# A change to a kernel

A Trainium2 kernel in Tile for eight cores. Each change is traced through the code before it is run; then its result is given, and at the end why.

## The inputs

From the reference program:

~~~python
kernel_name = 'mk_cond_resid_d2_seqx_r4_6558fc'
~~~

The reference program's inputs, by name, type and shape, before any split over the cores:

~~~text
x: bfloat16 [2, 1024, 256]
cond_256: bfloat16 [2, 64]
L0_cond_q_right: bfloat16 [4, 64]
L0_cond_spectral_gate: bfloat16 [1, 1, 1, 64]
L1_cond_Wq: bfloat16 [256, 256]
L1_cond_Wk: bfloat16 [256, 256]
L1_cond_Wv: bfloat16 [256, 256]
L1_cond_Wo: bfloat16 [256, 256]
L1_cond_g1w: bfloat16 [256, 64]
L1_cond_g1b: bfloat16 [256]
L1_cond_b1w: bfloat16 [256, 64]
L1_cond_b1b: bfloat16 [256]
L1_cond_g2w: bfloat16 [256, 64]
L1_cond_g2b: bfloat16 [256]
L1_cond_b2w: bfloat16 [256, 64]
L1_cond_b2b: bfloat16 [256]
L1_cond_gate_w: bfloat16 [1024, 256]
L1_cond_hid_w: bfloat16 [1024, 256]
L1_cond_out_w: bfloat16 [256, 1024]
~~~

## The kernel

This version passes the check below.

~~~python
import ml_dtypes
import numpy as np
from contextlib import ExitStack
import concourse.bass as bass
from concourse import mybir
from concourse.libnrt import PhysicalAddress
from concourse.replica_groups import get_dma_mask_from_physical, logical_to_physical_core_id
BF = mybir.dt.bfloat16
F32 = mybir.dt.float32
I32 = mybir.dt.int32
ACT = mybir.ActivationFunctionType
OP = mybir.AluOpType
AX = mybir.AxisListType
ET = mybir.EngineType
D_LO, D_HI = 1e-20, 1e30
def input_shard_spec():
    own = ("core_b", "hbm")
    return {
        "x": ("core_a", own, None),
        "L1_cond_gate_w": (own, None),
        "L1_cond_hid_w": (own, None),
        "L1_cond_out_w": (None, own),
    }
C_ID, C_DG, C_EYE, C_MSK, C_SEL = 0, 128, 192, 200, 208
N_SEL = 32
C_END = C_SEL + 2 * N_SEL
def _const_table():
    ls = np.array([[0, -1, -1, -1], [1, 0, -1, 1], [1, 1, 0, -1], [1, -1, 1, 0]], np.float32)
    rx = np.zeros((4, 4, 4), np.float32)
    rx[0] = np.eye(4)
    rx[1] = [[0, -1, 0, 0], [1, 0, 0, 0], [0, 0, 0, 1], [0, 0, -1, 0]]
    rx[2] = [[0, 0, -1, 0], [0, 0, 0, -1], [1, 0, 0, 0], [0, 1, 0, 0]]
    rx[3] = [[0, 0, 0, -1], [0, 0, 1, 0], [0, -1, 0, 0], [1, 0, 0, 0]]
    rx[1:] *= -1.0
    tab = np.zeros((128, C_END), np.float32)
    tab[:, C_ID:C_ID + 128] = np.eye(128)
    eye = np.eye(4)
    for p in range(128):
        jj = p // 64
        tab[p, C_DG + p % 64] = 1.0
        for i in range(4):
            for jt in range(2):
                tab[p, C_EYE + i * 2 + jt] = eye[i, 2 * jt + jj]
        tab[p, C_MSK + p // 16] = 0.25
    for jj in range(2):
        s = tab[:, C_SEL + jj * N_SEL:]
        s[0, 0:16] = eye.reshape(16)
        s[1, 0:16] = ls.reshape(16)
        for i in range(4):
            for jt in range(2):
                s[2 + i, 16 + jt * 4:20 + jt * 4] = rx[i].T[2 * jt + jj]
        s[0, 24] = s[1, 25] = 1.0
        for i in range(4):
            s[2 + i, 28 + i] = 1.0
    return tab
def kernel(tc, ins, outs):
    nc = tc.nc
    x = ins["x"].rearrange("b t d -> (b t) d")
    out = outs[0].rearrange("b t d -> (b t) d")
    W = lambda n: ins["L1_cond_" + n]
    table = nc.inline_tensor(_const_table().astype(ml_dtypes.bfloat16), name="const_table")
    pe, a, v, g, sp = nc.tensor, nc.scalar, nc.vector, nc.gpsimd, nc.sync
    with ExitStack() as es:
        cp = es.enter_context(tc.tile_pool(name="cp", bufs=1))
        wk = es.enter_context(tc.tile_pool(name="wk", bufs=2))
        pp = es.enter_context(tc.tile_pool(name="pp", bufs=7))
        ps = es.enter_context(tc.tile_pool(name="ps", bufs=1, space=bass.MemoryType.PSUM))
        ct = lambda shape, dt, name: cp.tile(shape, dt, name=name)
        wt_ = lambda shape, dt, name: wk.tile(shape, dt, tag=name, name=name)
        ntile = [0]
        def bank(b, nb=1):
            ntile[0] += 1
            return ps.tile([128, 512 * nb], F32, name=f"ps{ntile[0]}", offset=b * 2048)
        landA = ct([128, 8, 256], BF, "landA")
        landB = ct([128, 8, 258], BF, "landB")
        landR = ct([128, 8, 256], BF, "landR")
        v.memset(landB[:, :, 256:257], 1.0)
        KR = ct([128, 3, 512], BF, "KR")
        VR = ct([128, 3, 544], BF, "VR")
        FR = ct([128, 3, 1536], BF, "FR")
        cc = es.enter_context(tc.collective(replica_groups=[list(range(8))],
                                            shared_outs=[landA[:], landB[:], landR[:], KR[:], VR[:], FR[:]], sems=5))
        kvsem, fsem, semA, semB, semR = cc.sems
        main = tc.manual_schedule(engines={ET.PE, ET.Activation, ET.DVE, ET.Pool, ET.SP})
        main.__enter__()
        qn = ct([6, 64], BF, "qn")
        gt = ct([1, 64], BF, "gt")
        tab = ct([128, C_END], BF, "tab")
        xs = ct([128, 2, 256], BF, "xs")
        gw = ct([128, 4, 2, 64], BF, "gw")
        gb = ct([128, 4, 2], BF, "gb")
        tb = ct([128, 64], BF, "tb")
        wn = {n: ct([128, 2, 256], BF, n) for n in ["Wq", "Wk", "Wv", "Wo", "gate_w", "hid_w", "out_w"]}
        qp = lambda n: W(n).rearrange("(q p) d -> p q d", p=128)
        qb = lambda n: W(n).rearrange("(q p) -> p q", p=128)
        sp.dma_start(out=tab[:], in_=table[:, :])
        a.dma_start(out=qn[0:2], in_=ins["cond_256"][:, :])
        sp.dma_start(out=qn[2:6], in_=ins["L0_cond_q_right"][:, :])
        a.dma_start(out=gt[:], in_=ins["L0_cond_spectral_gate"].rearrange("a b c d -> (a b c) d"))
        a.dma_start(out=wn["Wv"][:], in_=qp("Wv"))
        a.preload_act_table_set("natural_log_exp_and_others")
        sp.dma_start(out=xs[:], in_=x.rearrange("(q p) d -> p q d", p=128))
        for i, n in enumerate(["g1", "b1"]):
            g.dma_start(out=gw[:, i], in_=qp(n + "w"))
        sp.dma_start(out=wn["Wq"][:], in_=qp("Wq"))
        sp.dma_start(out=wn["Wk"][:], in_=qp("Wk"))
        bat = sp.snap(sp.partition_id() // 4)
        sp.dma_start(out=tb[:], in_=ins["cond_256"][bass.ds(bat, 1), :].partition_broadcast(128))
        for i, n in enumerate(["g1", "b1"]):
            sp.dma_start(out=gb[:, i], in_=qb(n + "b"))
        for n in ["gate_w", "hid_w", "out_w", "Wo"]:
            sp.dma_start(out=wn[n][:], in_=qp(n))
        for i, n in ((2, "g2"), (3, "b2")):
            sp.dma_start(out=gw[:, i], in_=qp(n + "w"))
            sp.dma_start(out=gb[:, i], in_=qb(n + "b"))
        ident = tab[:, C_ID:C_ID + 128]
        jk = ct([128, 512], BF, "jk")
        VA = ct([128, 544], BF, "VA")
        VAv = VA[:].rearrange("p (k h d) -> p k h d", k=2, h=16)
        v.memset(jk[:], 0.0)
        jones = ct([128, 128], BF, "jones")
        v.memset(jones[:], 1.0)
        mean = ct([128, 128], BF, "mean")
        v.memset(mean[:], 1.0 / 256)
        mhalf = ct([128, 1], F32, "mhalf")
        v.memset(mhalf[:], -0.5)
        v.memset(VAv[:, :, :, 16:17], 1.0)
        epsn = ct([128, 1], F32, "epsn")
        epsq = ct([128, 1], F32, "epsq")
        v.memset(epsn[:], 1e-6)
        v.memset(epsq[:], 1e-8)
        def warm(k, tile, n=512):
            for _ in range(k):
                pe.matmul(tile[:, 0:n], jk[:, 0:128], jk[:, 0:n], start=True, stop=True)
        oJ = bank(7)
        warm(4, oJ)
        mf = ct([128, 8], F32, "mf")
        g.tensor_copy(mf[:], tab[:, C_MSK:C_MSK + 8])
        tq = bank(0)
        for jj in range(2):
            r = slice(64 * jj, 64 * jj + 64)
            pe.matmul(tq[r, 0:N_SEL], qn[:], tab[0:6, C_SEL + jj * N_SEL:C_SEL + (jj + 1) * N_SEL],
                      start=True, stop=True)
        tg = bank(1)
        for jj in range(2):
            r = slice(64 * jj, 64 * jj + 64)
            pe.matmul(tg[r, 0:1], gt[:], jones[0:1, 0:1], start=True, stop=True)
        qs = ct([128, N_SEL], F32, "qs")
        v.tensor_copy(qs[:], tq[:, 0:N_SEL])
        sq = ct([128, 2, 4], F32, "sq")
        q8 = qs[:, 24:32].rearrange("p (a b) -> p a b", a=2)
        v.tensor_mul(sq[:], q8, q8)
        nn = ct([128, 2], F32, "nn")
        lnn = ct([128, 2], F32, "lnn")
        lns = ct([128, 1], F32, "lns")
        rs = ct([128, 1], F32, "rs")
        prod = ct([128, 4, 2, 4], F32, "prod")
        Lb = qs[:, 0:16].rearrange("p (i o k) -> p i o k", i=4, o=1).broadcast_to([128, 4, 2, 4])
        Rb = qs[:, 16:24].rearrange("p (o j k) -> p o j k", o=1, j=2).broadcast_to([128, 4, 2, 4])
        M8 = ct([128, 8], F32, "M8")
        v.tensor_reduce(nn[:], sq[:], AX.X, OP.add)
        a.activation(lnn[:], nn[:], ACT.Ln, bias=epsq[:], accum_out=lns[:])
        a.activation(rs[:], lns[:], ACT.Exp, scale=-0.5)
        v.tensor_tensor(prod[:], Lb, Rb, OP.mult)
        v.tensor_reduce(M8[:].rearrange("p (i j) -> p i j", i=4), prod[:], AX.X, OP.add)
        v.tensor_scalar(M8[:], M8[:], tg[:, 0:1], None, OP.mult)
        M = ct([128, 4, 2], BF, "M")
        v.scalar_tensor_tensor(M[:].rearrange("p i j -> p (i j)"), M8[:], rs[:], tab[:, C_EYE:C_EYE + 8],
                               OP.mult, OP.add)
        A = ct([128, 2, 256], BF, "A")
        A2 = ct([128, 2, 256], BF, "A2")
        dg = tab[:, C_DG:C_DG + 64].rearrange("p (o c) -> p o c", o=1).broadcast_to([128, 4, 64])
        for jt in range(2):
            v.tensor_tensor(A[:, jt].rearrange("p (i c) -> p i c", i=4), dg,
                            M[:, :, jt:jt + 1].broadcast_to([128, 4, 64]), OP.mult)
        gains, gprods, bbs = [], [], []
        def gain_products(s):
            gp = ct([128, 4, 64], F32, f"gprod{s}")
            g.tensor_tensor(gp[:], gw[:, 2 * s:2 * s + 2].rearrange("p a q d -> p (a q) d"),
                            tb[:].rearrange("p (o d) -> p o d", o=1).broadcast_to([128, 4, 64]), OP.mult)
            gprods.append(gp)
        def gain_sums(s):
            gs = ct([128, 4], F32, f"gs{s}")
            v.tensor_reduce(gs[:], gprods[s][:], AX.X, OP.add)
            v.tensor_tensor(gs[:], gs[:], gb[:, 2 * s:2 * s + 2].rearrange("p a q -> p (a q)"), OP.add)
            gains.append(gs)
        gain_products(0)
        def transpose4(src, t16):
            for i in range(2):
                for q in range(2):
                    pe.transpose(t16[:, i * 256 + q * 128:i * 256 + q * 128 + 128],
                                 src[:, q, i * 128:(i + 1) * 128], ident)
        flat = lambda t: t.rearrange("p a b -> p (a b)")
        xT = ct([128, 2, 256], BF, "xT")
        wt = {n: ct([128, 2, 256], BF, n + "T") for n in ["Wq", "Wk", "Wv", "Wo"]}
        FW = ct([128, 3, 512], BF, "FW")
        t = bank(2)[:].bitcast(BF)
        transpose4(xs, t)
        a.copy(flat(xT[:]), t[:, 0:512])
        tqk = bank(3)[:].bitcast(BF)
        transpose4(wn["Wq"], tqk)
        KT = ct([128, 2, 256], BF, "KT")
        Qs = ct([128, 2, 2, 128], BF, "Qs")
        QP = ct([128, 2, 2, 8, 128], BF, "QP")
        xn = ct([128, 2, 256], BF, "xn")
        tsl = [slice(q * 128, (q + 1) * 128) for q in range(2)]
        x1T = [bank(4 + q)[:, 0:256] for q in range(2)]
        tv16 = bank(6)[:].bitcast(BF)
        def mean_square(dst, sqs):
            for i in range(2):
                pe.matmul(dst, mean[:], sqs[:, i * 128:(i + 1) * 128], start=i == 0, stop=i == 1)
        def ln_exp(src, eps, name):
            ln = wt_([128, 128], F32, "ln")
            inv = wt_([128, 128], F32, name)
            a.activation(ln[:], src, ACT.Ln, bias=eps)
            a.activation(inv[:], ln[:], ACT.Exp, scale=-0.5)
            return inv
        for q in range(2):
            for c in range(2):
                for i in range(2):
                    pe.matmul(x1T[q][:, c * 128:(c + 1) * 128], A[:, i, c * 128:(c + 1) * 128], xT[:, i, tsl[q]],
                              start=i == 0, stop=i == 1)
            if q == 0:
                transpose4(wn["Wk"], tqk[:, 512:1024])
        sqs = [wt_([128, 256], BF, "sqs") for q in range(2)]
        for q in range(2):
            a.activation(sqs[q][:], x1T[q], ACT.Square)
        v.tensor_copy(flat(wt["Wq"][:]), tqk[:, 0:512])
        v.tensor_copy(flat(wt["Wk"][:]), tqk[:, 512:1024])
        gain_sums(0)
        bbb = ct([128, 2, 128], BF, "bbb")
        for i in range(2):
            v.tensor_scalar(bbb[:, i], jones[:], gains[0][:, 2 + i:3 + i], None, OP.mult)
        ms = [bank(0)[:, 0:128], bank(1)[:, 0:128]]
        t7 = bank(7)
        mean_square(ms[0], sqs[0])
        mean_square(ms[1], sqs[1])
        inv1 = [ln_exp(ms[q], epsn[:], "inv") for q in range(2)]
        transpose4(wn["Wv"], tv16)
        warm(3, t7, 256)
        a.copy(flat(wt["Wv"][:]), tv16[:, 0:512])
        def own_xn(q):
            for i in range(2):
                v.scalar_tensor_tensor(xn[:, i, tsl[q]], x1T[q][:, i * 128:(i + 1) * 128], gains[0][:, i:i + 1],
                                       inv1[q][:], OP.mult, OP.mult)
        pr = {}
        def bias_proj(nm, c, dst):
            for i in range(2):
                pe.matmul(dst, wt[nm][:, i, c * 128:(c + 1) * 128], bbb[:, i], start=i == 0, stop=False)
        def own_proj(q, nm, c, dst):
            for i in range(2):
                pe.matmul(dst, wt[nm][:, i, c * 128:(c + 1) * 128], xn[:, i, tsl[q]], start=False, stop=i == 1)
        def q_masks(lt, c, hs, eng):
            for h in hs:
                if eng is a:
                    a.activation(QP[:, lt, c, h], Qs[:, lt, c], ACT.Copy, scale=mf[:, h:h + 1])
                else:
                    eng.tensor_scalar(QP[:, lt, c, h], Qs[:, lt, c], tab[:, C_MSK + h:C_MSK + h + 1], None, OP.mult)
        def own_v(q, t):
            for i in range(2):
                pe.matmul(t[:, 0:256], bbb[:, i], wt["Wv"][:, i], start=i == 0, stop=False)
            for i in range(2):
                pe.matmul(t[:, 0:256], xn[:, i, tsl[q]], wt["Wv"][:, i], start=False, stop=i == 1)
        def own_v_out():
            v.tensor_copy(VAv[:, :, :, 0:16], vb[:].rearrange("p (k h d) -> p k h d", k=2, h=16))
        def keys(slot, c, kt):
            if slot == 0:
                return KT[:, c, kt * 128:(kt + 1) * 128]
            return KR[:, slot - 1, c * 256 + kt * 128:c * 256 + kt * 128 + 128]
        def vals(slot, kt, h):
            if slot == 0:
                return VAv[:, kt, h, :]
            return VR[:, slot - 1, kt * 272 + h * 17:kt * 272 + h * 17 + 17]
        def fw(n, s):
            j = ("gate_w", "hid_w", "out_w").index(n)
            return (FW[:, j] if s == 0 else FR[:, s - 1, j * 512:(j + 1) * 512]).rearrange("p (i m) -> p i m", i=2)
        own = [[(0, kt, 0, 0, hf) for kt in range(2) for hf in range(2)] +
               [(0, kt, 0, 1, hf) for hf in range(2) for kt in range(2)],
               [(0, kt, 1, c, hf) for c in range(2) for kt in range(2) for hf in range(2)]]
        rem = [[(s, kt, lt, c, hf) for s in range(1, 4) for kt in range(2) for c in range(2) for hf in range(2)]
               for lt in range(2)]
        EARLY = 6
        units = own[0] + own[1][:EARLY] + rem[0] + own[1][EARLY:] + rem[1]
        sizes = [1, 1, 2, 2, 2] + [3] * 18 + [2]
        tiles, k = [], 0
        for w in sizes:
            tiles.append(units[k:k + w])
            k += w
        n = len(tiles)
        St, Pt, O, ndone = {}, {}, {}, {0: 0, 1: 0}
        tile_of = {u: (i, j) for i, us in enumerate(tiles) for j, u in enumerate(us)}
        def scores(i):
            S = St[i] = bank(3 * (i % 2), len(tiles[i]))
            for j, (s, kt, lt, c, hf) in enumerate(tiles[i]):
                pe.matmul(S[:, j * 512:(j + 1) * 512], keys(s, c, kt),
                          QP[:, lt, c, hf * 4:hf * 4 + 4].rearrange("p h l -> p (h l)"), start=True, stop=True)
        def probs(i):
            w = len(tiles[i]) * 512
            P = Pt[i] = pp.tile([128, 1536], BF, tag="P", name="P")
            a.activation(P[:, 0:w], St.pop(i)[:, 0:w], ACT.Exp)
        def weighted(us):
            for u in us:
                s, kt, lt, c, hf = u
                i, j = tile_of[u]
                if lt not in O:
                    O[lt] = bank(6 + lt)
                for hh in range(4):
                    h = c * 8 + hf * 4 + hh
                    pe.matmul(O[lt][:, h * 17:(h + 1) * 17], Pt[i][:, j * 512 + hh * 128:j * 512 + hh * 128 + 128],
                              vals(s, kt, h), start=ndone[lt] == 0, stop=ndone[lt] == 127)
                    ndone[lt] += 1
        twt = {}
        def weight_tr(nm, t16):
            twt[nm] = t16
            transpose4(wn[nm], t16)
        def weight_out(nm):
            dst = flat(wt["Wo"][:]) if nm == "Wo" else FW[:, ("gate_w", "hid_w", "out_w").index(nm)]
            v.tensor_copy(dst, twt[nm][:, 0:512])
        def arms(engines):
            for arm in tc.SwitchCoreId(engines, n=512):
                r = arm.logical % 8
                yield arm, r, lambda d: logical_to_physical_core_id(
                    (arm.logical - r + d) % 128, arm.node_id_4, trn_type="TRN2")
        def send_to_batch(pairs, sem):
            for arm, r, phys in arms([ET.Pool]):
                for s in range(1, 4):
                    dst = phys(r // 4 * 4 + (r + s) % 4)
                    pa = PhysicalAddress.from_phys(dst, node_id=arm.node_id_4)
                    mask = get_dma_mask_from_physical(arm.pa.phys, dst)
                    for src, land_ in pairs:
                        cc.remote_dma(land_[:, 3 - s], src, remote_sem=sem, pid=pa.pnc, routing_id=pa.rid,
                                      dma_engine_mask=mask)
        OT = ct([128, 2, 256], BF, "OT")
        xn2 = ct([128, 2, 256], BF, "xn2")
        act = ct([128, 8, 256], BF, "act")
        resA, resB = landA[:, 0], landB[:, 0]
        okt = ct([128, 2, 16], BF, "okt")
        k4 = lambda t: t.rearrange("p (k l) -> p k l", k=4)
        class Tail:
            def __init__(self, lt):
                self.lt = lt
                self.ls = slice(lt * 128, (lt + 1) * 128)
                self.hv, self.e = {}, {}
            def norm(self):
                Ov = self.Ov = O[self.lt][:, 0:272].rearrange("p (h d) -> p h d", h=16)
                rec = wt_([128, 16, 1], F32, "rec")
                v.reciprocal(rec[:], Ov[:, :, 16:17])
                On = self.On = wt_([128, 256], BF, "On")
                v.tensor_tensor(On[:].rearrange("p (h d) -> p h d", h=16), Ov[:, :, 0:16],
                                rec[:].broadcast_to([128, 16, 16]), OP.mult)
            def check(self):
                ok = wt_([128, 16, 1], F32, "ok")
                v.tensor_scalar(ok[:], self.Ov[:, :, 16:17], D_LO, None, OP.is_ge)
                v.scalar_tensor_tensor(okt[:, self.lt].rearrange("p (h o) -> p h o", o=1),
                                       self.Ov[:, :, 16:17], D_HI, ok[:], OP.is_le, OP.mult)
            def tr(self, b):
                t16 = bank(b)[:].bitcast(BF)
                for i in range(2):
                    pe.transpose(t16[:, i * 128:(i + 1) * 128], self.On[:, i * 128:(i + 1) * 128], ident)
                v.tensor_copy(OT[:, :, self.ls], t16[:, 0:256].rearrange("p (i l) -> p i l", i=2))
            def h0(self, b):
                self.h = bank(b)[:, 0:256]
                for c in range(2):
                    for i in range(2):
                        pe.matmul(self.h[:, c * 128:(c + 1) * 128], A[:, i, c * 128:(c + 1) * 128],
                                  xT[:, i, self.ls], start=c == 0 and i == 0, stop=False)
            def h1(self):
                for c in range(2):
                    for i in range(2):
                        pe.matmul(self.h[:, c * 128:(c + 1) * 128], wt["Wo"][:, i, c * 128:(c + 1) * 128],
                                  OT[:, i, self.ls], start=False, stop=c == 1 and i == 1)
            def square_act(self):
                self.sq = wt_([128, 256], BF, "sqs")
                a.activation(self.sq[:], self.h, ACT.Square)
            def square_dve(self):
                hs = wt_([128, 256], F32, "hs")
                v.tensor_copy(hs[:], self.h)
                self.h = hs[:]
                self.sq = wt_([128, 256], BF, "sqs")
                v.tensor_tensor(self.sq[:], hs[:], hs[:], OP.mult)
            def scale_g(self):
                self.hg = wt_([128, 256], F32, "hg")
                for i in range(2):
                    cs = slice(i * 128, (i + 1) * 128)
                    v.tensor_scalar(self.hg[:, cs], self.h[:, cs], gains[1][:, i:i + 1], None, OP.mult)
            def rms_pool(self, b):
                t = bank(b)
                for i in range(2):
                    pe.matmul(t[:, 0:1], self.sq[:, i * 128:(i + 1) * 128], mean[:, 0:1], start=i == 0, stop=i == 1)
                ss = wt_([128, 1], F32, "ss")
                self.inv1 = wt_([128, 1], F32, "inv1")
                v.tensor_scalar(ss[:], t[:, 0:1], 1e-6, None, OP.add)
                g.tensor_tensor(self.inv1[:], ss[:], mhalf[:], OP.pow)
            def spread(self, b):
                dgi = wt_([128, 128], BF, "dgi")
                v.tensor_scalar(dgi[:], ident, self.inv1[:], None, OP.mult)
                self.inv = bank(b)[:, 0:128]
                pe.matmul(self.inv, jones[:], dgi[:], start=True, stop=True)
            def xn(self):
                us = [wt_([128, 128], F32, f"u{i}") for i in range(2)]
                for i in range(2):
                    v.tensor_tensor(us[i][:], self.hg[:, i * 128:(i + 1) * 128], self.inv, OP.mult)
                a.activation(xn2[:, 0, self.ls], us[0][:], ACT.Identity, bias=gains[1][:, 2:3])
                v.tensor_scalar(xn2[:, 1, self.ls], us[1][:], gains[1][:, 3:4], None, OP.add)
            def xn_dve(self):
                for i in range(2):
                    u = wt_([128, 128], F32, f"u{i}")
                    v.tensor_tensor(u[:], self.hg[:, i * 128:(i + 1) * 128], self.inv, OP.mult)
                    v.tensor_scalar(xn2[:, i, self.ls], u[:], gains[1][:, 2 + i:3 + i], None, OP.add)
            def proj(self, nm, hf, b, ks=range(4)):
                if 0 in ks:
                    self.hv[nm, hf] = bank(b)
                t = self.hv[nm, hf]
                for k in ks:
                    w = fw(nm, hf * 2 + k // 2)
                    for i in range(2):
                        pe.matmul(t[:, k * 128:(k + 1) * 128], w[:, i, (k % 2) * 128:(k % 2) * 128 + 128],
                                  xn2[:, i, self.ls], start=i == 0, stop=i == 1)
            def keep(self, nm, hf):
                k = ct([128, 512], F32, f"{nm}{hf}")
                v.tensor_copy(k[:], self.hv[nm, hf][:])
                self.hv[nm, hf] = k
            def silu(self, hf):
                self.e[hf] = wt_([128, 512], F32, "e")
                a.activation(self.e[hf][:], self.hv["gate_w", hf][:], ACT.Silu)
            def silu_out(self, hf, parts=1):
                w = 4 // parts
                for k in range(0, 4, w):
                    v.tensor_tensor(act[:, hf * 4 + k:hf * 4 + k + w, self.ls], k4(self.e[hf][:])[:, k:k + w],
                                    k4(self.hv["hid_w", hf][:])[:, k:k + w], OP.mult)
            def y0(self, b):
                self.y = bank(b)
                for i in range(2):
                    pe.matmul(self.y[:, 0:256], xT[:, i, self.ls], A2[:, i], start=i == 0, stop=False)
                    pe.matmul(self.y[:, 0:256], OT[:, i, self.ls], wt["Wo"][:, i], start=False, stop=False)
            def y1(self, hf):
                for k in range(hf * 4, hf * 4 + 4):
                    pe.matmul(self.y[:, 0:256], act[:, k, self.ls], fw("out_w", k // 2)[:, k % 2],
                              start=False, stop=k == 7)
            def out(self, eng):
                dst = (resA, resB[:, 0:256])[self.lt]
                if eng is a:
                    a.copy(dst, self.y[:, 0:256])
                else:
                    v.tensor_copy(dst, self.y[:, 0:256])
        TA, TB = Tail(0), Tail(1)
        slots = {i: [] for i in range(n)}
        def at(i, *fs):
            slots[i] += fs
        iA = max(tile_of[u][0] for u in rem[0])
        late = own[1][:EARLY]
        lag = {0: [], 1: tiles[0], 2: tiles[1] + tiles[2]}
        def late_weights():
            t = bank(7)[:].bitcast(BF)
            twt["out_w"], twt["Wo"] = t[:, 0:512], t[:, 512:1024]
        def part(nm, i):
            for q in range(2):
                pe.transpose(twt[nm][:, i * 256 + q * 128:i * 256 + q * 128 + 128],
                             wn[nm][:, q, i * 128:(i + 1) * 128], ident)
        at(5, lambda: weight_out("gate_w"), lambda: weight_out("hid_w"), late_weights, lambda: part("out_w", 0))
        at(6, lambda: part("out_w", 1), lambda: part("Wo", 0))
        at(7, lambda: part("Wo", 1), lambda: weight_out("out_w"), lambda: weight_out("Wo"), lambda: gain_sums(1))
        at(9, lambda: weighted(late[:2]))
        at(10, lambda: weighted(late[2:4]))
        at(11, lambda: weighted(late[4:]))
        at(iA, TA.norm, TA.check)
        pre = {iA + 1: lambda: TA.tr(6)}
        at(iA + 1, lambda: TA.h0(6), TA.h1, TA.square_dve)
        at(iA + 2, lambda: TA.rms_pool(6), TA.scale_g)
        at(iA + 3, lambda: TA.spread(6))
        at(iA + 3, TA.xn_dve)
        at(iA + 4, lambda: TA.proj("gate_w", 0, 6, (0, 1)))
        at(iA + 5, lambda: TA.proj("gate_w", 0, 6, (2, 3)), lambda: TA.keep("gate_w", 0))
        at(iA + 6, lambda: TA.proj("hid_w", 0, 6, (0, 1)))
        at(iA + 7, lambda: TA.proj("hid_w", 0, 6, (2, 3)), lambda: TA.keep("hid_w", 0))
        at(n - 2, lambda: TB.h0(0), lambda: TA.proj("gate_w", 1, 1))
        qc0, kc0, kr, qr, vb = bank(0)[:, 0:128], bank(2)[:, 0:128], bank(3), bank(6), bank(1)
        bias_proj("Wk", 0, kc0)
        bias_proj("Wq", 0, qc0)
        own_xn(0)
        own_proj(0, "Wk", 0, kc0)
        own_proj(0, "Wq", 0, qc0)
        own_xn(1)
        a.copy(KT[:, 0, tsl[0]], kc0)
        v.tensor_copy(Qs[:, 0, 0], qc0)
        bias_proj("Wk", 0, kr[:, 0:128])
        own_proj(1, "Wk", 0, kr[:, 0:128])
        bias_proj("Wq", 1, qr[:, 0:128])
        own_proj(0, "Wq", 1, qr[:, 0:128])
        q_masks(0, 0, range(3), v)
        q_masks(0, 0, (3, 4, 5), a)
        scores(0)
        q_masks(0, 0, (6, 7), v)
        v.tensor_copy(KT[:, 0, tsl[1]], kr[:, 0:128])
        v.tensor_copy(Qs[:, 0, 1], qr[:, 0:128])
        kr = bank(5)
        for q in range(2):
            bias_proj("Wk", 1, kr[:, tsl[q]])
            own_proj(q, "Wk", 1, kr[:, tsl[q]])
        scores(1)
        q_masks(0, 1, range(4), v)
        q_masks(0, 1, (5, 6, 7), g)
        v.tensor_copy(KT[:, 1], kr[:, 0:256])
        t7 = t7[:].bitcast(BF)
        for i in range(n):
            probs(i)
            if i + 2 < n:
                scores(i + 2)
            if i == 0:
                own_v(0, vb)
                own_v(1, vb[:, 256:512])
                own_v_out()
                q_masks(0, 1, (4,), v)
                qr = bank(6)
                for c in range(2):
                    bias_proj("Wq", c, qr[:, c * 128:(c + 1) * 128])
                    own_proj(1, "Wq", c, qr[:, c * 128:(c + 1) * 128])
                v.tensor_copy(Qs[:, 1], qr[:, 0:256].rearrange("p (c l) -> p c l", c=2))
                q_masks(1, 0, range(8), v)
                q_masks(1, 1, range(8), v)
            if i == 2:
                weight_tr("gate_w", t7[:, 0:512])
            if i == 3:
                weight_tr("hid_w", t7[:, 512:1024])
            if i in pre:
                pre[i]()
            weighted(lag.get(i, tiles[i] if i not in (5, 6) else []))
            for f in slots[i]:
                f()
            if i == 1:
                send_to_batch(((KT[:].rearrange("p c m -> p (c m)"), KR), (VA[:], VR)), kvsem)
                cc.wait_inc(kvsem, 6 * 16, acquire=[KR[:], VR[:]])
                gain_products(1)
                g.tensor_scalar(A2[:], A[:], 2.0, None, OP.mult)
            if i == 8:
                send_to_batch(((FW[:].rearrange("p j m -> p (j m)"), FR),), fsem)
                cc.wait_inc(fsem, 3 * 16, acquire=[FR[:]])
        a.preload_act_table_set("silu_and_others")
        TA.proj("hid_w", 1, 2)
        TB.norm()
        TB.tr(3)
        TB.check()
        TA.silu(0)
        TA.y0(5)
        TB.h1()
        TB.square_act()
        TA.silu_out(0)
        TB.rms_pool(4)
        TB.y0(7)
        TA.y1(0)
        TB.scale_g()
        TA.silu(1)
        TB.spread(4)
        TB.xn()
        tcnt = bank(6)
        pe.matmul(tcnt[:, 0:32], jones[:], okt[:].rearrange("p a h -> p (a h)"), start=True, stop=True)
        cnt = ct([128, 1], F32, "cnt")
        cnti = ct([1, 1], I32, "cnti")
        TB.proj("gate_w", 0, 3)
        TB.proj("hid_w", 0, 0)
        TB.silu(0)
        TA.silu_out(1)
        TB.proj("gate_w", 1, 1)
        TB.silu(1)
        TA.y1(1)
        TB.proj("hid_w", 1, 2)
        TB.silu_out(0)
        TA.out(v)
        TB.y1(0)
        TB.silu_out(1, 2)
        TB.y1(1)
        TB.out(a)
        v.tensor_reduce(cnt[:], tcnt[:, 0:32], AX.X, OP.add)
        v.tensor_copy(cnti[:], cnt[0:1])
        v.tensor_scalar(resB[:, 256:258], cnt[:].broadcast_to([128, 2]), 4095.5, None, OP.is_ge)
        def send_to_root(land_, src, sem, arm, r, phys):
            root = phys(0)
            pa = PhysicalAddress.from_phys(root, node_id=arm.node_id_4)
            cc.remote_dma(land_[:, r], src, remote_sem=sem, pid=pa.pnc, routing_id=pa.rid,
                          dma_engine_mask=get_dma_mask_from_physical(arm.pa.phys, root))
        def root_wait(land_, sem, phys):
            nrecv = sum(get_dma_mask_from_physical(phys(s), phys(0)).bit_count() for s in range(1, 8))
            cc.wait_inc(sem, nrecv, acquire=[land_[:, 1:8]])
        halves = out.rearrange("(r q p) d -> q p r d", p=128, q=2)
        def store(q, land_):
            sp.dma_start(out=halves[q], in_=land_[:, :, 0:256])
        for arm, r, phys in arms([ET.Pool, ET.SP]):
            if r == 0:
                cc.wait_entry_barrier(synchronizes=[landA[:]])
                root_wait(landA, semA, phys)
                store(0, landA)
            else:
                send_to_root(landA, resA, semA, arm, r, phys)
        main.__exit__(None, None, None)
        good = nc.values_load(cnti[0:1, 0:1], min_val=0, max_val=4096)
        with tc.If(good < 4096):
            for lt in range(2):
                O[lt] = bank(6 + lt)
                for h in range(16):
                    c, hh = h // 8, h % 8
                    S = bank(3 * (h % 2), 2)
                    for s in range(4):
                        mv = KT[:, c, :] if s == 0 else KR[:, s - 1, c * 256:c * 256 + 256]
                        pe.matmul(S[:, s * 256:(s + 1) * 256], QP[:, lt, c, hh], mv, start=True, stop=True)
                    mx = wt_([128, 1], F32, "mx")
                    v.tensor_reduce(mx[:], S[:], AX.X, OP.max)
                    v.tensor_scalar(mx[:], mx[:], -1.0, None, OP.mult)
                    P = pp.tile([128, 1536], BF, tag="P", name="P")
                    a.activation(P[:, 0:1024], S[:], ACT.Exp, bias=mx[:])
                    t16 = bank(2 + 3 * (h % 2))[:].bitcast(BF)
                    for k in range(8):
                        pe.transpose(t16[:, k * 128:(k + 1) * 128], P[:, k * 128:(k + 1) * 128], ident)
                    PT = pp.tile([128, 1536], BF, tag="P", name="PT")
                    v.tensor_copy(PT[:, 0:1024], t16)
                    for k in range(8):
                        pe.matmul(O[lt][:, h * 17:(h + 1) * 17], PT[:, k * 128:(k + 1) * 128], vals(k // 2, k % 2, h),
                                  start=(h == 0 and k == 0), stop=(h == 15 and k == 7))
                T = Tail(lt)
                T.norm()
                T.tr(3)
                T.h0(4)
                T.h1()
                T.square_act()
                T.rms_pool(5)
                T.scale_g()
                T.spread(5)
                T.xn()
                for hf in range(2):
                    T.proj("gate_w", hf, 0)
                    T.proj("hid_w", hf, 1)
                    T.silu(hf)
                    T.silu_out(hf)
                T.y0(2)
                T.y1(0)
                T.y1(1)
                T.out(a)
        for arm, r, phys in arms([ET.Pool, ET.SP]):
            if r == 0:
                cc.wait_entry_barrier(synchronizes=[landB[:]])
                root_wait(landB, semB, phys)
                store(1, landB)
                root_wait(landR, semR, phys)
            else:
                send_to_root(landB, resB, semB, arm, r, phys)
                send_to_root(landR, resA, semR, arm, r, phys)
        allok = ct([1, 1], F32, "allok")
        alloki = ct([1, 1], I32, "alloki")
        v.tensor_reduce(allok[:], landB[0:1, :, 256], AX.X, OP.min)
        v.tensor_copy(alloki[:], allok[:])
        fine = nc.values_load(alloki[0:1, 0:1], engines=[ET.SP], min_val=0, max_val=1)
        with tc.If(fine < 1):
            for arm, r, phys in arms([ET.SP]):
                if r == 0:
                    sp.dma_start(out=halves[0][:, 0], in_=resA)
                    sp.dma_start(out=halves[0][:, 1:8], in_=landR[:, 1:8])
~~~

## The check

Each version is built for the chip and then run in the instruction-level simulator with its race detector on. The run must end, and the outputs must be finite and agree with the reference within bounds. A version can fail by a data race, a semaphore race, a deadlock, NaN or inf, wrong values, a read of memory that it has not written, or a refusal by the build. The simulator fills memory that was never written with NaN and refuses most reads of bytes that still belong to an earlier tile. Tile gives a tile its slot at its first write; tiles of one tag take their slots in the order in which the code first writes them, while other ready work may be reordered; a deadlock over slots is found when the kernel is built.

## Change 1, to the kernel above

~~~diff
--- before.py
+++ after.py
@@ -102,12 +102,12 @@
         sp.dma_start(out=xs[:], in_=x.rearrange("(q p) d -> p q d", p=128))
         for i, n in enumerate(["g1", "b1"]):
             g.dma_start(out=gw[:, i], in_=qp(n + "w"))
+        for i, n in enumerate(["g1", "b1"]):
+            g.dma_start(out=gb[:, i], in_=qb(n + "b"))
+        bat = sp.snap(sp.partition_id() // 4)
+        sp.dma_start(out=tb[:], in_=ins["cond_256"][bass.ds(bat, 1), :].partition_broadcast(128))
         sp.dma_start(out=wn["Wq"][:], in_=qp("Wq"))
         sp.dma_start(out=wn["Wk"][:], in_=qp("Wk"))
-        bat = sp.snap(sp.partition_id() // 4)
-        sp.dma_start(out=tb[:], in_=ins["cond_256"][bass.ds(bat, 1), :].partition_broadcast(128))
-        for i, n in enumerate(["g1", "b1"]):
-            sp.dma_start(out=gb[:, i], in_=qb(n + "b"))
         for n in ["gate_w", "hid_w", "out_w", "Wo"]:
             sp.dma_start(out=wn[n][:], in_=qp(n))
         for i, n in ((2, "g2"), (3, "b2")):
@@ -133,7 +133,7 @@
             for _ in range(k):
                 pe.matmul(tile[:, 0:n], jk[:, 0:128], jk[:, 0:n], start=True, stop=True)
         oJ = bank(7)
-        warm(4, oJ)
+        warm(5, oJ)
         mf = ct([128, 8], F32, "mf")
         g.tensor_copy(mf[:], tab[:, C_MSK:C_MSK + 8])
         tq = bank(0)
@@ -194,11 +194,11 @@
         xT = ct([128, 2, 256], BF, "xT")
         wt = {n: ct([128, 2, 256], BF, n + "T") for n in ["Wq", "Wk", "Wv", "Wo"]}
         FW = ct([128, 3, 512], BF, "FW")
+        warm(2, oJ)
         t = bank(2)[:].bitcast(BF)
         transpose4(xs, t)
         a.copy(flat(xT[:]), t[:, 0:512])
         tqk = bank(3)[:].bitcast(BF)
-        transpose4(wn["Wq"], tqk)
         KT = ct([128, 2, 256], BF, "KT")
         Qs = ct([128, 2, 2, 128], BF, "Qs")
         QP = ct([128, 2, 2, 8, 128], BF, "QP")
@@ -220,21 +220,21 @@
                 for i in range(2):
                     pe.matmul(x1T[q][:, c * 128:(c + 1) * 128], A[:, i, c * 128:(c + 1) * 128], xT[:, i, tsl[q]],
                               start=i == 0, stop=i == 1)
-            if q == 0:
-                transpose4(wn["Wk"], tqk[:, 512:1024])
         sqs = [wt_([128, 256], BF, "sqs") for q in range(2)]
         for q in range(2):
             a.activation(sqs[q][:], x1T[q], ACT.Square)
+        transpose4(wn["Wq"], tqk)
+        ms = [bank(0)[:, 0:128], bank(1)[:, 0:128]]
+        mean_square(ms[0], sqs[0])
+        transpose4(wn["Wk"], tqk[:, 512:1024])
+        mean_square(ms[1], sqs[1])
+        gain_sums(0)
         v.tensor_copy(flat(wt["Wq"][:]), tqk[:, 0:512])
-        v.tensor_copy(flat(wt["Wk"][:]), tqk[:, 512:1024])
-        gain_sums(0)
         bbb = ct([128, 2, 128], BF, "bbb")
         for i in range(2):
             v.tensor_scalar(bbb[:, i], jones[:], gains[0][:, 2 + i:3 + i], None, OP.mult)
-        ms = [bank(0)[:, 0:128], bank(1)[:, 0:128]]
+        v.tensor_copy(flat(wt["Wk"][:]), tqk[:, 512:1024])
         t7 = bank(7)
-        mean_square(ms[0], sqs[0])
-        mean_square(ms[1], sqs[1])
         inv1 = [ln_exp(ms[q], epsn[:], "inv") for q in range(2)]
         transpose4(wn["Wv"], tv16)
         warm(3, t7, 256)
@@ -261,7 +261,7 @@
                 pe.matmul(t[:, 0:256], bbb[:, i], wt["Wv"][:, i], start=i == 0, stop=False)
             for i in range(2):
                 pe.matmul(t[:, 0:256], xn[:, i, tsl[q]], wt["Wv"][:, i], start=False, stop=i == 1)
-        def own_v_out():
+        def own_v_out(vb):
             v.tensor_copy(VAv[:, :, :, 0:16], vb[:].rearrange("p (k h d) -> p k h d", k=2, h=16))
         def keys(slot, c, kt):
             if slot == 0:
@@ -372,17 +372,15 @@
             def square_act(self):
                 self.sq = wt_([128, 256], BF, "sqs")
                 a.activation(self.sq[:], self.h, ACT.Square)
+                hs = wt_([128, 256], F32, "hs")
+                a.copy(hs[:], self.h)
+                self.h = hs[:]
             def square_dve(self):
                 hs = wt_([128, 256], F32, "hs")
                 v.tensor_copy(hs[:], self.h)
                 self.h = hs[:]
                 self.sq = wt_([128, 256], BF, "sqs")
                 v.tensor_tensor(self.sq[:], hs[:], hs[:], OP.mult)
-            def scale_g(self):
-                self.hg = wt_([128, 256], F32, "hg")
-                for i in range(2):
-                    cs = slice(i * 128, (i + 1) * 128)
-                    v.tensor_scalar(self.hg[:, cs], self.h[:, cs], gains[1][:, i:i + 1], None, OP.mult)
             def rms_pool(self, b):
                 t = bank(b)
                 for i in range(2):
@@ -399,14 +397,10 @@
             def xn(self):
                 us = [wt_([128, 128], F32, f"u{i}") for i in range(2)]
                 for i in range(2):
-                    v.tensor_tensor(us[i][:], self.hg[:, i * 128:(i + 1) * 128], self.inv, OP.mult)
-                a.activation(xn2[:, 0, self.ls], us[0][:], ACT.Identity, bias=gains[1][:, 2:3])
-                v.tensor_scalar(xn2[:, 1, self.ls], us[1][:], gains[1][:, 3:4], None, OP.add)
-            def xn_dve(self):
+                    v.scalar_tensor_tensor(us[i][:], self.h[:, i * 128:(i + 1) * 128], gains[1][:, i:i + 1], self.inv,
+                                           OP.mult, OP.mult)
                 for i in range(2):
-                    u = wt_([128, 128], F32, f"u{i}")
-                    v.tensor_tensor(u[:], self.hg[:, i * 128:(i + 1) * 128], self.inv, OP.mult)
-                    v.tensor_scalar(xn2[:, i, self.ls], u[:], gains[1][:, 2 + i:3 + i], None, OP.add)
+                    v.tensor_scalar(xn2[:, i, self.ls], us[i][:], gains[1][:, 2 + i:3 + i], None, OP.add)
             def proj(self, nm, hf, b, ks=range(4)):
                 if 0 in ks:
                     self.hv[nm, hf] = bank(b)
@@ -464,17 +458,16 @@
         at(10, lambda: weighted(late[2:4]))
         at(11, lambda: weighted(late[4:]))
         at(iA, TA.norm, TA.check)
-        pre = {iA + 1: lambda: TA.tr(6)}
-        at(iA + 1, lambda: TA.h0(6), TA.h1, TA.square_dve)
-        at(iA + 2, lambda: TA.rms_pool(6), TA.scale_g)
-        at(iA + 3, lambda: TA.spread(6))
-        at(iA + 3, TA.xn_dve)
-        at(iA + 4, lambda: TA.proj("gate_w", 0, 6, (0, 1)))
+        pre = {iA + 4: lambda: TA.spread(6)}
+        at(iA + 1, lambda: TA.tr(6))
+        at(iA + 2, lambda: TA.h0(6), TA.h1, TA.square_dve)
+        at(iA + 3, lambda: TA.rms_pool(6))
+        at(iA + 4, TA.xn, lambda: TA.proj("gate_w", 0, 6, (0, 1)))
         at(iA + 5, lambda: TA.proj("gate_w", 0, 6, (2, 3)), lambda: TA.keep("gate_w", 0))
         at(iA + 6, lambda: TA.proj("hid_w", 0, 6, (0, 1)))
         at(iA + 7, lambda: TA.proj("hid_w", 0, 6, (2, 3)), lambda: TA.keep("hid_w", 0))
-        at(n - 2, lambda: TB.h0(0), lambda: TA.proj("gate_w", 1, 1))
-        qc0, kc0, kr, qr, vb = bank(0)[:, 0:128], bank(2)[:, 0:128], bank(3), bank(6), bank(1)
+        at(n - 2, lambda: TA.proj("gate_w", 1, 1))
+        qc0, kc0, kr, qr = bank(0)[:, 0:128], bank(2)[:, 0:128], bank(3), bank(6)
         bias_proj("Wk", 0, kc0)
         bias_proj("Wq", 0, qc0)
         own_xn(0)
@@ -504,14 +497,17 @@
         t7 = t7[:].bitcast(BF)
         for i in range(n):
             probs(i)
+            if i in pre:
+                pre[i]()
             if i + 2 < n:
                 scores(i + 2)
             if i == 0:
+                vb = bank(2)
                 own_v(0, vb)
                 own_v(1, vb[:, 256:512])
-                own_v_out()
+                own_v_out(vb)
                 q_masks(0, 1, (4,), v)
-                qr = bank(6)
+                qr = bank(5)
                 for c in range(2):
                     bias_proj("Wq", c, qr[:, c * 128:(c + 1) * 128])
                     own_proj(1, "Wq", c, qr[:, c * 128:(c + 1) * 128])
@@ -522,8 +518,6 @@
                 weight_tr("gate_w", t7[:, 0:512])
             if i == 3:
                 weight_tr("hid_w", t7[:, 512:1024])
-            if i in pre:
-                pre[i]()
             weighted(lag.get(i, tiles[i] if i not in (5, 6) else []))
             for f in slots[i]:
                 f()
@@ -536,22 +530,28 @@
                 send_to_batch(((FW[:].rearrange("p j m -> p (j m)"), FR),), fsem)
                 cc.wait_inc(fsem, 3 * 16, acquire=[FR[:]])
         a.preload_act_table_set("silu_and_others")
+        TB.h0(0)
         TA.proj("hid_w", 1, 2)
         TB.norm()
         TB.tr(3)
-        TB.check()
         TA.silu(0)
+        TA.silu(1)
         TA.y0(5)
         TB.h1()
         TB.square_act()
         TA.silu_out(0)
+        TA.silu_out(1)
+        TB.y0(7)
         TB.rms_pool(4)
-        TB.y0(7)
         TA.y1(0)
-        TB.scale_g()
-        TA.silu(1)
+        t6 = bank(6)
+        warm(1, t6)
+        TB.check()
         TB.spread(4)
         TB.xn()
+        TA.y1(1)
+        warm(1, t6)
+        TA.out(a)
         tcnt = bank(6)
         pe.matmul(tcnt[:, 0:32], jones[:], okt[:].rearrange("p a h -> p (a h)"), start=True, stop=True)
         cnt = ct([128, 1], F32, "cnt")
@@ -559,20 +559,17 @@
         TB.proj("gate_w", 0, 3)
         TB.proj("hid_w", 0, 0)
         TB.silu(0)
-        TA.silu_out(1)
+        v.tensor_reduce(cnt[:], tcnt[:, 0:32], AX.X, OP.add)
+        v.tensor_copy(cnti[:], cnt[0:1])
+        v.tensor_scalar(resB[:, 256:258], cnt[:].broadcast_to([128, 2]), 4095.5, None, OP.is_ge)
         TB.proj("gate_w", 1, 1)
         TB.silu(1)
-        TA.y1(1)
         TB.proj("hid_w", 1, 2)
         TB.silu_out(0)
-        TA.out(v)
         TB.y1(0)
         TB.silu_out(1, 2)
         TB.y1(1)
         TB.out(a)
-        v.tensor_reduce(cnt[:], tcnt[:, 0:32], AX.X, OP.add)
-        v.tensor_copy(cnti[:], cnt[0:1])
-        v.tensor_scalar(resB[:, 256:258], cnt[:].broadcast_to([128, 2]), 4095.5, None, OP.is_ge)
         def send_to_root(land_, src, sem, arm, r, phys):
             root = phys(0)
             pa = PhysicalAddress.from_phys(root, node_id=arm.node_id_4)
@@ -622,7 +619,6 @@
                 T.h1()
                 T.square_act()
                 T.rms_pool(5)
-                T.scale_g()
                 T.spread(5)
                 T.xn()
                 for hf in range(2):
~~~

### Trace

1. The hunks in order.
 - DMA hunk: `gb[:, 0:2]` (g1, b1 biases) moves from the SP queue to the Pool queue. `bat` and `tb` move ahead of Wq and Wk.
 - `warm(5, oJ)` and a new `warm(2, oJ)`, bank 7.
 - `transpose4(wn["Wq"], tqk)` and the Wk one (bank 3) move behind the squares, with `ms` (banks 0, 1) between them. `gain_sums(0)` and the copies are reordered.
 - `own_v_out(vb)` takes an argument.
 - `square_act` also copies `h` to tag `hs`. `scale_g`, tag `hg` and `xn_dve` go, and `xn` uses a three-operand op.
 - TA's slots: tr, h0/h1, rms_pool and spread each move one trip later. `pre` now holds spread at iA+4, ahead of `scores`.
 - `vb` becomes bank 2 and the second `qr` bank 5.
 - Tail: `TB.h0(0)`, `TA.silu(1)`, `TA.silu_out(1)`, `TB.y0(7)`, `TB.check()`, `TA.y1(1)`, `TA.out` and the count ops move; `t6 = bank(6)` is new.
 - Fallback block: `T.scale_g()` removed.

2. DMA hunk. Who writes `gb` before `gain_sums(0)`? `g.dma_start(out=gb[:, i], in_=qb(n + "b"))` does, under the same name and shape [128, 2]. A plain DMA from Pool is legal by the Trainium skill's DMA page. `bat` is assigned before `tb` uses it. Closed.

3. Warm-ups. `oJ` was first written by the five matmuls and is written again before `t7 = bank(7)` gets its first write in `warm(3, t7, 256)`. The old bank 7 tile has no later access, so this ordering holds.

4. Bank 3 and `ms`. PE order is Wq transposes, ms[0], Wk transposes, ms[1]. Could the second transpose disturb the first? They use columns 0:512 and 512:1024 (bf16) of one bank and nothing accumulates there. Both DVE copies stand after both writes. Bank 0's `tq` was read into `qs`, and bank 1's `tg` by the M8 multiply, both earlier. `bbb` is written after `gain_sums(0)`, so its scalar exists.

5. `vb` and `qr` at i = 0. Sizes are 1, 1, 2, 2, 2, 3..., so S0 is bank 0, S1 bank 3, S2 banks 0-1, S3 banks 3-4, S4 banks 0-1, S5 banks 3-5, S6 banks 0-2. `vb = bank(2)` is written after `scores(2)`, which stops at bank 1, and bank 2's `kc0` was already copied to KT. `qr = bank(5)` follows the copy of `kr` to KT[:, 1]. S5 is issued at i = 3. In the passing code `vb` was bank 1, so own_v had to wait for `probs(2)`, later in the text. That ended because ACT could reach `probs(2)` without own_v. A first write waiting on a later reader is therefore possible, and fatal only if that reader depends on the waiting engine.

6. New `xn`. `self.h` is `hs[:]` in SBUF for TA (`square_dve`) and TB or T (`square_act`); `self.inv` is PSUM. That is one PSUM tensor input, which the Trainium skill's PSUM page allows on VectorE. `gains[1][:, i:i + 1]` is a [128, 1] scalar. Tag `hs` has two slots and two main-path users. No caller of `scale_g` or `xn_dve` is left.

7. TA's slots. Units 14..37 are rem[0]; 37 falls in tile 5 + 29 // 3 = 14, so iA = 14 and n = 24. Bank 6 runs O[0] (norm, check at 14), tr at 15, h at 16, rms at 17, inv at 18 and gate_w at 18-19. At i = 18, spread waits on `inv1` from Pool, which needs `ss`, issued at 17. PE stalls but nothing in that chain follows it on PE. Each tile's reader precedes the next tile's first write.

8. Tail, bank 7. O[1] is `bank(6 + lt)` = bank 7, last written by `weighted(tiles[23])`. Its readers are `TB.norm()` and `TB.check()`, the latter through `self.Ov[:, :, 16:17]`. In the old text check stood right after `TB.tr(3)`, before `TB.y0(7)`. Now the text reads `TB.y0(7)`, `TB.rms_pool(4)`, `TA.y1(0)`, `warm(1, t6)`, `TB.check()`. Does the new tile `self.y = bank(7)` get its bytes while O[1] still has a reader to come? Tile generates a release that depends on all accessors, so y0's first matmul must wait for check's last read.

9. Can check run without PE passing y0? On DVE, between norm and check: OT copy, `silu_out(0)`, `silu_out(1)`, then in rms_pool `v.tensor_scalar(ss[:], t[:, 0:1], 1e-6, None, OP.add)`, then check. `ss` reads bank 4, written by rms_pool's PE matmuls. Those stand after `TB.y0(7)` on PE. The block is under `tc.manual_schedule` with PE and DVE both listed, so each runs in written order. The loop is:
 - PE y0(7) waits for the release of O[1];
 - the release waits for DVE check;
 - check stands behind `ss` on DVE;
 - `ss` waits for PE's rms matmul;
 - that matmul stands behind y0(7) on PE.
 Unlike the `vb` case of step 5, the late reader needs the stalled engine. The cycle closes on every core.

10. Could free reordering open it? If DVE were allowed to hoist check above `ss`, the cycle would vanish, since check needs only O[1]. The manual schedule names DVE, which speaks against that.

11. The remaining tail. S23 holds banks 3-4 and is read by `probs(23)` before tr(3) and rms_pool(4). `TA.y0(5)` follows S21's read. Tag `e` has two slots: TA takes both, and both are consumed by silu_out before TB's silus. `t6` and `tcnt` share bank 6 in order, with no pending reader. `tcnt` follows check, and the count reads follow `tcnt`. TB's `h` in bank 0 is drained by `a.copy` before hid_w 0 enters.

12. Forecast. The one fault found is the bank 7 tile change: `TB.check()` moved behind both `TB.y0(7)` and the `ss` read. It is the same on every timing, and the wait cycle should be found when the kernel is built, before values matter. A stale read of O[1] would be the alternative only if the release ignored check, which the all-accessors rule excludes. A deadlock is expected.

Verdict before the run: it deadlocks (chance of passing: 7 in 100).

### Result

The version deadlocked.

~~~text
concourse.bass_interp.DeadlockException: Deadlock detected!
Tile ps57_5522 (needed by I-5523, InstMatmult from kernel.py::428) is waiting for a slot of tag 'offset=14336 bytes=2048 bufs=1 align_bytes=32' of pool 'ps' (bufs=1); all of that tag's slots are held by ps33_5144.
If the tiles on a line above must be live at the same time, raise bufs= for their tag or give some of them another tag.
If tiles on the same bytes must be live at the same time, give one of them other bytes, for example with offset= or a larger ring window.
Core 0, ins I-5524, InstMatmult from kernel.py::429 deadlocked waiting for instruction I-5523, InstMatmult from kernel.py::428 to start in instruction I-5524
Core 0, ins I-5525, InstMatmult from kernel.py::428 deadlocked waiting for instruction I-5524, InstMatmult from kernel.py::429 to start in instruction I-5525
Core 0, ins I-5526, InstMatmult from kernel.py::429 deadlocked waiting for instruction I-5525, InstMatmult from kernel.py::428 to start in instruction I-5526
Core 0, ins I-5528, InstMatmult from kernel.py::387 deadlocked waiting for instruction I-5526, InstMatmult from kernel.py::429 to start in instruction I-5528
Core 0, ins I-5529, InstMatmult from kernel.py::387 deadlocked waiting for instruction I-5528, InstMatmult from kernel.py::387 to start in instruction I-5529
Core 0, ins I-5532, InstTensorScalarPtr from kernel.py::390 deadlocked waiting for instruction I-5529, InstMatmult from kernel.py::387 to complete in instruction I-5532
Core 0, ins I-5533, InstTensorTensor from kernel.py::391 deadlocked waiting for instruction I-5532, InstTensorScalarPtr from kernel.py::390 to complete in instruction I-5533
Core 0, ins I-5534, InstMatmult from kernel.py::432 deadlocked waiting for instruction I-5529, InstMatmult from kernel.py::387 to start in instruction I-5534
Core 0, ins I-5535, InstMatmult from kernel.py::432 deadlocked waiting for instruction I-5534, InstMatmult from kernel.py::432 to start in instruction I-5535
[cut]
~~~

## Trying a fix

Steps 8 and 9 found it. Offset 14336 is bank 7; ps33_5144, likely O[1], holds it against ps57_5522, which y0's I-5523 needs. I-5529 is the rms matmul, I-5532 `ss`. `TB.check()` must precede `ss` on DVE. The message is cut.

~~~diff
--- before.py
+++ after.py
@@ -542,4 +542,5 @@
         TA.silu_out(0)
         TA.silu_out(1)
+        TB.check()
         TB.y0(7)
         TB.rms_pool(4)
@@ -547,5 +548,4 @@
         t6 = bank(6)
         warm(1, t6)
-        TB.check()
         TB.spread(4)
         TB.xn()
~~~

Check now follows `TA.silu_out(1)` on DVE and needs only O[1], so bank 7 is released without any PE work behind `TB.y0(7)`. Both silu products rest on matmuls and activations placed earlier. No tile or byte is added, and `okt` is still written before the count matmul. The remaining tail banks and the two `e` slots were recounted without another loop; a fault hidden behind the build stop remains the main risk. Chance of passing: 90 in 100.

The patched version passed the check.

The run confirms that the loop through bank 7 is gone and that no hidden fault stops the simulated check; the patched version was not run on a chip. The calls of `bank`, counted in the order in which they run, make `ps33` the tile of O[1] and `ps57` that of `TB.y0(7)`, so the "likely" above holds. The patch cures the fault. It gives up the late place of `TB.check()`: `TB.y0(7)`, and `TB.rms_pool(4)` behind it on PE, now wait until DVE has passed `TA.silu_out(1)` and check. That check "must precede `ss`" holds only while `TB.y0(7)` stands ahead of `TB.rms_pool(4)`: by the same reasoning, moving `TB.y0(7)` below check, ahead of `TB.spread(4)`, would open the loop too; this was not run. No hunk was tested alone.

## Why change 1 failed

The rule that decides the case is Tile's release: a slot is freed only after all accessors of the old tile, so the first write of the next tile waits even for a reader that stands later in the text. Such a wait ends only if that reader needs neither the write nor anything queued behind it. Before the change, `TB.check()` stood right after `TB.tr(3)`, ahead of `TB.y0(7)` and of `ss`, which protected these lines.

On a chip. The build stops while the instructions are being ordered, so no program exists and nothing reaches a chip.

The trace in hindsight. The forecast was right, and steps 8 and 9 decided it. Step 1 is false in one place: "tr, h0/h1, rms_pool and spread each move one trip later". `TA.tr(6)` stays in trip iA+1, moving only from `pre` to `slots`; h0/h1, rms_pool and spread move, to iA+2, iA+3 and iA+4. Step 7 has tr at 15, which is right. Step 10 left open whether DVE could hoist check; the deadlock shows that it was not hoisted. The hunks cleared in steps 2 to 7 stand unchanged in the patched version, which passed.

To carry over. When a read of a tile is moved later in a manually scheduled kernel, check that it still comes before the first write of the next tile on the same bytes, or at least needs neither that write nor anything queued behind it on the writing engine, directly or through another engine.
